# A change to a kernel

A Trainium2 kernel in Tile for eight cores. Each change is traced through the code before it is run; then its result is given, and at the end why.

## The inputs

The reference program's inputs, by name, type and shape, before any split over the cores:

~~~text
L0_attn_x: bfloat16 [8, 512, 128]
L0_ffn_gate_weight: bfloat16 [64, 128]
L0_ffn_e_bias: bfloat16 [64]
L0_ffn_w1: bfloat16 [64, 64, 128]
L0_ffn_w2: bfloat16 [64, 128, 64]
L0_ffn_w3: bfloat16 [64, 64, 128]
L0_ffn_shared_gate: bfloat16 [128, 128]
L0_ffn_shared_up: bfloat16 [128, 128]
L0_ffn_shared_down: bfloat16 [128, 128]
~~~

## The kernel

This version passes the check below.

~~~python
import ml_dtypes
import numpy as np
import concourse.bass as bass
from concourse import mybir
BF = mybir.dt.bfloat16
FP16 = mybir.dt.float16
F32 = mybir.dt.float32
ACT = mybir.ActivationFunctionType
ALU = mybir.AluOpType
AX = mybir.AxisListType
GROUPS = [list(range(8))]
def input_shard_spec():
    a = ("core_a", "core_b", "hbm")
    return {
        "L0_attn_x": (a, None, None),
        "L0_ffn_w1": (a, None, None),
        "L0_ffn_w2": (a, None, None),
        "L0_ffn_w3": (a, None, None),
    }
def kernel(tc, ins, outs):
    nc = tc.nc
    x, gate, ebias = ins["L0_attn_x"], ins["L0_ffn_gate_weight"], ins["L0_ffn_e_bias"]
    w1, w2, w3 = ins["L0_ffn_w1"], ins["L0_ffn_w2"], ins["L0_ffn_w3"]
    sg, su, sd = ins["L0_ffn_shared_gate"], ins["L0_ffn_shared_up"], ins["L0_ffn_shared_down"]
    out = outs[0]
    bf = ml_dtypes.bfloat16
    ident = np.eye(128, dtype=np.float32)
    p = np.arange(128)
    before = (p[:, None] < p[None, :]).astype(np.float32)
    cb_np = np.concatenate([before] * 3 + [before + ident] * 4, axis=1).astype(bf)
    tiny = np.broadcast_to(-(np.arange(64) + 1) * 1e-20, (128, 64)).astype(np.float32)
    hmask = (p[:, None] // 8 == np.arange(16)[None, :]).astype(np.float32)
    ca_np = np.concatenate([ident.astype(bf), hmask.view(bf), hmask.astype(bf)], axis=1)
    cf_np = np.concatenate([tiny, ident], axis=1).astype(np.float32)
    lt_np = -(np.arange(9)[None, :] < np.arange(8)[:, None]).astype(np.float32)
    lt_np[:, 8] = 128.5
    ca_d = nc.inline_tensor(ca_np, name="ca_tab")
    cb_d = nc.inline_tensor(cb_np, name="cb_tab")
    cf_d = nc.inline_tensor(cf_np, name="cf_tab")
    lt_d = nc.inline_tensor(lt_np, name="lt_tab")
    wk_d = [nc.dram_tensor(f"wk_dram{t}", [2, 32, 256], BF) for t in range(2)]
    xh_d = nc.dram_tensor("xh_dram", [16, 512, 8], BF)
    from contextlib import ExitStack
    BANK = 2048
    with ExitStack() as es:
        cp = es.enter_context(tc.sbuf_pool(name="const", bufs=1))
        wp = es.enter_context(tc.sbuf_pool(name="work", bufs=2))
        fb = es.enter_context(tc.sbuf_pool(name="fb", bufs=1))
        pp = es.enter_context(tc.psum_pool(name="pp", bufs=1))
        def ptile(shape, dt, tag, bank, bufs=1):
            return pp.tile(shape, dt, name=tag, tag=tag, offset=bank * BANK, bufs=bufs)
        def rt(shape, dt=F32):
            return ptile(shape, dt, f"rt{flip[0]}", 7 - flip[0])
        flip = [0]
        nmh = cp.tile([128, 1], F32, name="nmh")
        nc.gpsimd.memset(nmh[:], -0.5)
        euler = cp.tile([128, 1], F32, name="euler")
        nc.gpsimd.memset(euler[:], float(np.e))
        zero = cp.tile([128, 512], BF, name="zero")
        nc.vector.memset(zero[:], 0.0)
        def warm(n, width=512):
            pz = ptile([128, 512], F32, "po", 6)
            for _ in range(n):
                nc.tensor.matmul(pz[:, 0:width], zero[:, 0:128], zero[:, 0:width], start=True, stop=True)
        ones = cp.tile([128, 1], BF, name="ones")
        nc.gpsimd.memset(ones[:], 1.0)
        mean_w = cp.tile([128, 1], BF, name="mean_w")
        nc.gpsimd.memset(mean_w[:], 1.0 / 512)
        xm = cp.tile([128, 4, 16, 128], BF, name="xm")
        nc.vector.memset(xm[:, 0, 8:16], 0.0)
        nc.vector.memset(xm[:, 1], 0.0)
        nc.gpsimd.memset(xm[:, 2:4], 0.0)
        warm(5)
        ca = cp.tile([128, 176], BF, name="ca")
        nc.scalar.dma_start(out=ca[:], in_=ca_d[:, :])
        x_sb = cp.tile([128, 4, 128], BF, name="x_sb")
        nc.sync.dma_start(out=x_sb[:], in_=x[0].rearrange("(p k) d -> p k d", k=4))
        cf = cp.tile([128, 192], F32, name="cf")
        nc.sync.dma_start(out=cf[:], in_=cf_d[:, :])
        idb = ca[:, 0:128]
        hmb = ca[:, 160:176]
        hm = ca[:, 128:160].bitcast(F32)
        tiny_t, idf = cf[:, 0:64], cf[:, 64:192]
        graw = cp.tile([64, 128], BF, name="graw")
        nc.sync.dma_start(out=graw[:], in_=gate[:, :])
        w13raw = cp.tile([128, 2, 4, 128], BF, name="w13raw")
        w2raw = cp.tile([128, 8, 64], BF, name="w2raw")
        nc.sync.dma_start(out=w13raw[:, 0], in_=w1.rearrange("e f h -> (e f) h").rearrange("(q p) h -> p q h", p=128))
        nc.sync.dma_start(out=w13raw[:, 1], in_=w3.rearrange("e f h -> (e f) h").rearrange("(q p) h -> p q h", p=128))
        nc.sync.dma_start(out=w2raw[:], in_=w2.rearrange("e h f -> h e f"))
        xT = cp.tile([128, 512], BF, name="xT")
        pts2 = [ptile([128, 256], BF, "tt", 4, 2) for _ in range(2)]
        for k in range(4):
            nc.tensor.transpose(pts2[k // 2][:, (k % 2) * 128 : (k % 2 + 1) * 128], x_sb[:, k], idb)
        pmu = rt([128, 1])
        for k in range(4):
            nc.tensor.matmul(pmu[:], x_sb[:, k], mean_w[:], start=(k == 0), stop=(k == 3))
        nc.vector.tensor_copy(xT[:, 0:256], pts2[0][:])
        nc.scalar.copy(xT[:, 256:512], pts2[1][:])
        wbc = cp.tile([128, 2, 32, 256], BF, name="wbc")
        spare = wbc[:].rearrange("p t j c -> p (t j c)").rearrange("p (a b) -> p a b", b=512)
        xsq = spare[:, 31]
        nc.scalar.activation(xsq, xT[:], ACT.Square)
        def mask(eng, s, h):
            eng.tensor_scalar(xm[:, s, h], xT[:, s * 128 : (s + 1) * 128], hm[:, h : h + 1], None, ALU.mult)
        for h in list(range(8, 16)) + list(range(8)):
            s0 = 0 if h >= 8 else 1
            nc.sync.dma_start(
                out=xm[8 * h : 8 * h + 8, s0:4, h],
                in_=xT[8 * h : 8 * h + 8, s0 * 128 : 512].rearrange("p (s t) -> p s t", t=128),
            )
        eb_b = cp.tile([128, 64], BF, name="eb_b")
        nc.sync.dma_start(out=eb_b[:], in_=ebias[:].unsqueeze(0).broadcast_to([128, 64]))
        sraw = cp.tile([128, 3, 128], BF, name="sraw")
        nc.sync.dma_start(out=sraw[:, 0], in_=sg[:, :])
        nc.sync.dma_start(out=sraw[:, 1], in_=su[:, :])
        nc.sync.dma_start(out=sraw[:, 2], in_=sd[:, :])
        cb = cp.tile([128, 896], BF, name="cb")
        nc.sync.dma_start(out=cb[:], in_=cb_d[:, 0:896])
        ust = cb[:, 0:896]
        pid = nc.sync.partition_id()
        lt = cp.tile([64, 9], F32, name="lt")
        nc.sync.dma_start(out=lt[:], in_=lt_d[bass.ds(pid, 1), :].broadcast_to([64, 9]))
        for h in range(2):
            mask(nc.vector, 0, h)
        warm(2)
        musum = cp.tile([128, 1], F32, name="musum")
        muf = cp.tile([128, 16], F32, name="muf")
        mub = cp.tile([128, 2, 16], BF, name="mub")
        nc.vector.tensor_copy(musum[:], pmu[:])
        nc.vector.tensor_scalar(muf[:], hm, musum[:], None, ALU.mult)
        nc.vector.tensor_copy(mub[:, 0], muf[:])
        nc.vector.tensor_tensor(mub[:, 1], muf[:], mub[:, 0], ALU.subtract)
        mu2 = cp.tile([128, 16], BF, name="mu2")
        nc.gpsimd.tensor_tensor(mu2[:], mub[:, 0], mub[:, 0], ALU.mult)
        for h in range(2, 8):
            mask(nc.vector, 0, h)
        scr = spare[:, 24:30].bitcast(F32).rearrange("p (c a) b -> p c (a b)", a=2)
        sco, prd, slow = scr[:, 0], scr[:, 1], scr[:, 2].rearrange("p (s d) -> p s d", s=4)
        bad = cp.tile([128, 64], BF, name="bad")
        badr = cp.tile([128, 1], BF, name="badr")
        c156 = cp.tile([128, 128], BF, name="c156")
        nc.gpsimd.memset(c156[:], 156.0)
        flag = cp.tile([128, 1], mybir.dt.int32, name="flag")
        nc.gpsimd.memset(slow, 0.0)
        mone = cp.tile([128, 1], F32, name="mone")
        nc.gpsimd.memset(mone[:], -1.0)
        def range_check(pnrm):
            for k in range(4):
                nc.tensor.matmul(pnrm[:, k], xsq[:, k * 128 : (k + 1) * 128], hmb, start=True, stop=False)
                nc.tensor.matmul(pnrm[:, k], c156[:], mu2[:], start=False, stop=True)
            nc.vector.tensor_scalar(bad[:], pnrm[:].rearrange("p k h -> p (k h)"), 75.0, 0.0, ALU.is_gt, ALU.add, accum_out=badr[:])
        def range_flag():
            pf = rt([128, 1])
            nc.tensor.matmul(pf[:], c156[:], badr[:], start=True, stop=True)
            nc.vector.tensor_copy(flag[:], pf[:])
        def slow_attention():
            rv = nc.gpsimd.value_load(flag[0:1, 0:1], min_val=0, max_val=156 * 128 * 64)
            with tc.If(rv > 0):
                g = nc.gpsimd
                kb = spare[:, 0:8].rearrange("p a (b d) -> p (a b) d", d=8)
                kc = spare[:, 8:24].bitcast(F32).rearrange("p (d a) b -> p d (a b)", a=2)
                def tree(v, n, op):
                    while n > 1:
                        n //= 2
                        if op == ALU.add:
                            g.tensor_tensor(v[..., 0:n], v[..., 0:n], v[..., n : 2 * n], ALU.add)
                        else:
                            g.tensor_tensor(v[..., 0:n], v[..., 0:n], v[..., n : 2 * n], ALU.subtract)
                            g.tensor_scalar(v[..., 0:n], v[..., 0:n], 0.0, None, ALU.max)
                            g.tensor_tensor(v[..., 0:n], v[..., 0:n], v[..., n : 2 * n], ALU.add)
                g.dma_start(out=xh_d.rearrange("h (k p) d -> p k h d", p=128)[:, 0], in_=x_sb[:, 0].rearrange("p (h d) -> p h d", d=8))
                for k in range(1, 4):
                    g.dma_start(out=xh_d.rearrange("h (k p) d -> p k h d", p=128)[:, k], in_=x_sb[:, k].rearrange("p (h d) -> p h d", d=8))
                for h in range(16):
                    g.dma_start(out=kb, in_=xh_d[h : h + 1].broadcast_to([128, 512, 8]))
                    km = fb.tile([128, 8], F32, name="km")
                    g.tensor_copy(kc, kb.rearrange("p k d -> p d k"))
                    tree(kc, 512, ALU.add)
                    g.tensor_scalar(km[:], kc[:, :, 0], 1.0 / 512, None, ALU.mult)
                    g.tensor_tensor(kc, kb.rearrange("p k d -> p d k"), km[:].unsqueeze(2).broadcast_to([128, 8, 512]), ALU.subtract)
                    q = fb.tile([128, 8], F32, name="q")
                    o8 = fb.tile([128, 8], F32, name="o8")
                    for s in range(4):
                        g.tensor_tensor(q[:], x_sb[:, s, h * 8 : h * 8 + 8], km[:], ALU.subtract)
                        g.tensor_scalar(sco, kc[:, 0], q[:, 0:1], None, ALU.mult)
                        for d in range(1, 8):
                            g.tensor_scalar(prd, kc[:, d], q[:, d : d + 1], None, ALU.mult)
                            g.tensor_tensor(sco, sco, prd, ALU.add)
                        g.tensor_copy(prd, sco)
                        tree(prd, 512, ALU.max)
                        g.tensor_scalar(sco, sco, prd[:, 0:1], -87.0, ALU.subtract, ALU.max)
                        g.tensor_tensor(sco, euler[:].broadcast_to([128, 512]), sco, ALU.pow)
                        for d in range(8):
                            g.tensor_tensor(prd, sco, kb[:, :, d], ALU.mult)
                            tree(prd, 512, ALU.add)
                            g.tensor_copy(o8[:, d : d + 1], prd[:, 0:1])
                        tree(sco, 512, ALU.add)
                        g.tensor_tensor(sco[:, 0:1], sco[:, 0:1], mone[:], ALU.pow)
                        g.tensor_scalar(slow[:, s, h * 8 : h * 8 + 8], o8[:], sco[:, 0:1], None, ALU.mult)
        V = cp.tile([128, 64, 9], FP16, name="V")
        ck = cp.tile([128, 64], F32, name="ck")
        PE = {mybir.EngineType.PE}
        def prep_values():
            pkey = rt([128, 4, 16])
            for k in range(4):
                for c in range(2):
                    nc.tensor.matmul(pkey[:, k], xT[:, k * 128 : (k + 1) * 128], mub[:, c], start=(c == 0), stop=(c == 1))
            pnrm = ptile([128, 4, 16], F32, "tt", 4, 2)
            range_check(pnrm)
            ptw = ptile([128, 2, 512], BF, "rt1", 6)
            for m in range(2):
                for q in range(4):
                    nc.tensor.transpose(ptw[:, m, q * 128 : (q + 1) * 128], w13raw[:, m, q], idb)
            nc.vector.tensor_copy(wmine[:, 0:2], ptw[:])
            nc.scalar.activation(ck[:], pkey[:].rearrange("p k h -> p (k h)"), ACT.Exp, scale=-1.0)
            nc.vector.tensor_copy(V[:, :, 8], ck[:])
            nc.vector.tensor_tensor(
                V[:, :, 0:8],
                x_sb[:].rearrange("p k (h d) -> p (k h) d", d=8),
                ck[:].unsqueeze(2).broadcast_to([128, 64, 8]),
                ALU.mult,
            )
        wmine = cp.tile([128, 3, 512], BF, name="wmine")
        wall = cp.tile([128, 8, 3, 512], BF, name="wall")
        sT = cp.tile([128, 3, 128], BF, name="sT")
        gT = cp.tile([128, 64], F32, name="gT")
        ebp = cp.tile([128, 64], F32, name="ebp")
        def prep_weights():
            ptw = rt([128, 512], BF)
            for q in range(4):
                src = w2raw[:].rearrange("p e f -> p (e f)")[:, q * 128 : (q + 1) * 128]
                nc.tensor.transpose(ptw[:, q * 128 : (q + 1) * 128], src, idb)
                if q == 1:
                    yield
            nc.vector.tensor_copy(wmine[:, 2], ptw[:])
            yield
            pts = rt([128, 512], BF)
            for m in range(3):
                nc.tensor.transpose(pts[:, m * 128 : (m + 1) * 128], sraw[:, m], idb)
            nc.tensor.transpose(pts[:, 384:448], graw[:], idb[0:64, 0:64])
            yield
            nc.vector.tensor_copy(sT[:], pts[:, 0:384].rearrange("p (a b) -> p a b", a=3))
            nc.vector.tensor_copy(gT[:], pts[:, 384:448])
            nc.vector.tensor_scalar(ebp[:], eb_b[:], 0.5, None, ALU.add)
            yield
            with tc.collective(replica_groups=GROUPS, shared_outs=[wall[:]], sems=1) as cc:
                (recv,) = cc.sems
                cc.remote_dma_broadcast_einops(
                    wall[:].rearrange("p r m f -> p r (m f)"),
                    wmine[:].rearrange("p m f -> p (m f)"),
                    remote_sem=recv,
                    repeat="R p f -> S p R f",
                )
                yield
                cc.wait_inc(recv, 16, acquire=[wall[:]])
            yield
        x1 = cp.tile([128, 4, 128], F32, name="x1")
        x1T = cp.tile([128, 512], BF, name="x1T")
        Msel = cp.tile([128, 4, 64], BF, name="Msel")
        wTs = cp.tile([64, 512], F32, name="wTs")
        estash = cp.tile([128, 6, 16, 128], BF, name="estash")
        stash_ix = {(1, 0): 0, (2, 0): 1, (3, 0): 2, (2, 1): 3, (3, 1): 4, (3, 2): 5}
        def ln_stats(src):
            st = wp.tile([128, 6], F32, name="st")
            nc.vector.bn_stats(st[:], src)
            return ln_rest(st)
        def ln_rest(st):
            mv = wp.tile([128, 2], F32, name="mv", bufs=3)
            nc.vector.bn_aggr(mv[:], st[:])
            ve = wp.tile([128, 1], F32, name="ve")
            rs = wp.tile([128, 1], F32, name="rs", bufs=3)
            nc.gpsimd.tensor_scalar(ve[:], mv[:, 1:2], 1.0, 1e-5, ALU.mult, ALU.add)
            nc.gpsimd.tensor_tensor(rs[:], ve[:], nmh[:], ALU.pow)
            return mv, rs
        def layernorm(dst, src):
            mv, rs = ln_stats(src)
            nc.vector.tensor_scalar(dst, src, mv[:, 0:1], rs[:], ALU.subtract, ALU.mult)
        units = [(s_, h0, nh) for s_, nh in ((0, 2), (1, 2), (2, 4), (3, 8)) for h0 in range(0, 16, nh)]
        def scores(s, h0, nh):
            nk = 4 - s
            w = nh * 128
            ps = ptile([128, 1024], F32, "S", 0, 2)
            for jj in range(nk):
                for c in range(0, w, 512):
                    c1 = min(w, c + 512)
                    nc.tensor.matmul(
                        ps[:, jj * w + c : jj * w + c1],
                        xT[:, (s + jj) * 128 : (s + jj + 1) * 128],
                        xm[:, s, h0 : h0 + nh].rearrange("p h t -> p (h t)")[:, c:c1],
                        start=True,
                        stop=True,
                    )
            es_t = wp.tile([128, 1024], BF, name="es_t", bufs=5)
            nc.scalar.activation(es_t[:, 0 : nk * w], ps[:, 0 : nk * w], ACT.Exp)
            return es_t
        def keep_transposed(s, h0, nh, es_t):
            nk = 4 - s
            if nk == 1:
                return
            ptt = ptile([128, nk - 1, nh, 128], BF, "tt", 4, 2)
            for jj in range(1, nk):
                for i in range(nh):
                    nc.tensor.transpose(ptt[:, jj - 1, i], es_t[:, (jj * nh + i) * 128 : (jj * nh + i + 1) * 128], idb)
            i0 = stash_ix[(s + 1, s)]
            nc.vector.tensor_copy(estash[:, i0 : i0 + nk - 1, h0 : h0 + nh], ptt[:])
        def pv(s, h0, nh, es_t, po, i0=0, i1=None):
            for i in range(i0, i1 or nh):
                h = h0 + i
                for j in range(4):
                    lhs = (
                        es_t[:, ((j - s) * nh + i) * 128 : ((j - s) * nh + i + 1) * 128]
                        if j >= s
                        else estash[:, stash_ix[(s, j)], h]
                    )
                    nc.tensor.matmul(po[:, h], lhs, V[:, j * 16 + h], start=(j == 0), stop=(j == 3))
        def route(s, po):
            rc = wp.tile([128, 16], F32, name="rc")
            nc.vector.reciprocal(rc[:], po[:, :, 8])
            yield None
            att = wp.tile([128, 128], F32, name="att")
            nc.vector.tensor_tensor(
                att[:].rearrange("p (h d) -> p h d", d=8),
                po[:, :, 0:8],
                rc[:].unsqueeze(2).broadcast_to([128, 16, 8]),
                ALU.mult,
            )
            yield None
            nc.vector.copy_predicated(att[:], flag[:].broadcast_to([128, 128]), slow[:, s])
            yield 0
            ys = wp.tile([128, 128], F32, name="ys", bufs=3)
            nc.vector.tensor_tensor(ys[:], att[:], x_sb[:, s], ALU.add)
            yield None
            st = wp.tile([128, 6], F32, name="st")
            nc.vector.bn_stats(st[:], ys[:])
            yield None
            mv, rs = ln_rest(st)
            yield 1
            nc.vector.tensor_scalar(x1[:, s], ys[:], mv[:, 0:1], rs[:], ALU.subtract, ALU.mult)
            yield 2
            p1 = ptile([128, 128], F32, "gu1", 1) if s == 1 else rt([128, 128])
            nc.tensor.transpose(p1[:], x1[:, s], idf)
            yield 3
            x1Tf = wp.tile([128, 128], F32, name="x1Tf")
            if s == 1:
                nc.vector.tensor_copy(x1T[:, 128:256], p1[:])
                nc.vector.tensor_copy(x1Tf[:], p1[:])
            else:
                nc.scalar.copy(x1Tf[:], p1[:])
            if s == 0:
                nc.scalar.copy(x1T[:, 0:128], p1[:])
            yield 4
            pl = ptile([128, 64], F32, "gu3", 3) if s == 1 else rt([128, 64])
            nc.tensor.matmul(pl[:], x1Tf[:], gT[:], start=True, stop=True)
            th = wp.tile([128, 64], F32, name="th", bufs=4)
            nc.scalar.activation(th[:], pl[:], ACT.Tanh, scale=0.5)
            yield 5
            sc = wp.tile([128, 64], F32, name="sc", bufs=4)
            nc.gpsimd.tensor_scalar(sc[:], th[:], 0.5, 0.5, ALU.mult, ALU.add)
            sfc = wp.tile([128, 64], F32, name="sfc", bufs=3)
            nc.vector.scalar_tensor_tensor(sfc[:], th[:], 0.5, ebp[:], ALU.mult, ALU.add)
            yield None
            m8 = wp.tile([128, 8, 8], F32, name="m8")
            for gidx in range(8):
                nc.vector.max(m8[:, gidx], sfc[:, gidx * 8 : (gidx + 1) * 8])
                yield None
            gs = wp.tile([128, 8], F32, name="gs")
            nc.vector.tensor_tensor(gs[:], m8[:, :, 0], m8[:, :, 1], ALU.add)
            yield None
            gm = wp.tile([128, 8], F32, name="gm")
            nc.vector.max(gm[:], gs[:])
            yield 6
            tmp = wp.tile([128, 64], F32, name="tmp", bufs=4)
            nc.vector.scalar_tensor_tensor(
                tmp[:].rearrange("p (a b) -> p a b", b=8),
                gs[:].unsqueeze(2).broadcast_to([128, 8, 8]),
                gm[:, 3:4],
                sfc[:].rearrange("p (a b) -> p a b", b=8),
                ALU.is_ge,
                ALU.mult,
            )
            yield None
            nc.vector.tensor_tensor(tmp[:], tmp[:], tiny_t, ALU.add)
            yield None
            t8 = wp.tile([128, 8], F32, name="t8", bufs=4)
            nc.vector.max(t8[:], tmp[:])
            yield None
            nc.vector.tensor_scalar(Msel[:, s], tmp[:], t8[:, 7:8], None, ALU.is_ge)
            yield 7
            wu = wp.tile([128, 64], F32, name="wu", bufs=4)
            den = wp.tile([128, 1], F32, name="den", bufs=4)
            nc.vector.scalar_tensor_tensor(wu[:], tmp[:], t8[:, 7:8], sc[:], ALU.is_ge, ALU.mult, accum_out=den[:])
            yield None
            nc.vector.tensor_scalar(den[:], den[:], 1e-20, 0.4, ALU.add, ALU.mult)
            yield None
            nc.vector.reciprocal(den[:], den[:])
            yield None
            (nc.gpsimd if s == 0 else nc.vector).tensor_scalar(wu[:], wu[:], den[:], None, ALU.mult)
            yield 8
            if s < 2:
                pwt[s] = rt([64, 2 * s + 1, 128])
            pw = pwt[0][:, 0] if s == 0 else pwt[1][:, s - 1]
            nc.tensor.transpose(pw, wu[:], idf)
            if s >= 2:
                nc.gpsimd.tensor_copy(x1T[:, s * 128 : (s + 1) * 128], x1Tf[:])
            yield 9
            if s < 2:
                nc.scalar.copy(wTs[:, s * 128 : (s + 1) * 128], pw)
            elif s == 3:
                nc.vector.tensor_copy(wTs[:, 256:512], pwt[1][:, 1:3].rearrange("p a b -> p (a b)"))
            yield 10
        def seq(order):
            for b in map(int, order.replace(" ", "")):
                flip[0] = 1 if b in (0, 3) and done[b] < 7 else 0
                got = next(R[b])
                if got is not None:
                    done[b] = got
        done = {}
        pwt = {}
        prs = cp.tile([128, 17, 2, 512], BF, name="prs")
        def wtile(j, m):
            return sT[:, m] if j == 32 else wall[:, j // 4, m, (j % 4) * 128 : (j % 4 + 1) * 128]
        ffn_units = [(q, t) for t in range(2) for q in range(17)]
        gu = {}
        def ffn_mm(k, fill=0):
            q, t = ffn_units[k]
            tok = slice(256 * t, 256 * t + 256)
            n = 2 if q < 16 else 1
            pair = []
            for m in range(2):
                bank = (4 + k % 2 if k < 15 else 4 + (k - 13) % 3 if k < 27 else 4 + (k + 1) % 2) if m == 0 else k % 4 if k < 26 else (k - 26) % 3
                pm = ptile([128, 2, 256], F32, f"gu{bank}", bank)
                for _ in range(fill * m):
                    nc.tensor.matmul(pm[:].rearrange("p a b -> p (a b)"), zero[:, 0:128], zero[:], start=True, stop=True)
                for i in range(n):
                    nc.tensor.matmul(pm[:, i], wtile(2 * q + i, m), x1T[:, tok], start=True, stop=True)
                pair.append(pm)
            gu[k] = pair
        halves = {}
        def ffn_silu(k):
            n = 2 if ffn_units[k][0] < 16 else 1
            sl = wp.tile([128, 2, 256], BF, name="sl", bufs=10)
            nc.scalar.activation(sl[:, 0:n], gu[k][0][:, 0:n], ACT.Silu)
            halves[k] = sl
        def ffn_up(k, kind):
            n = 2 if ffn_units[k][0] < 16 else 1
            pu = gu.pop(k)[1]
            if kind != "D":
                ub = wp.tile([128, 2, 256], BF, name="ub", bufs=8)
                nc.scalar.copy(ub[:, 0:n], pu[:, 0:n])
                pu = ub
            halves[k] = halves[k], pu, kind
        def ffn_act(k, kind):
            ffn_silu(k)
            ffn_up(k, kind)
        def ffn_mul(k):
            q, t = ffn_units[k]
            n = 2 if q < 16 else 1
            sl, pu, kind = halves.pop(k)
            (nc.gpsimd if kind == "P" else nc.vector).tensor_tensor(
                prs[:, q, 0:n, 256 * t : 256 * t + 256], pu[:, 0:n], sl[:, 0:n], ALU.mult
            )
        call = cp.tile([64, 9, 1], F32, name="call")
        nc.gpsimd.memset(call[:, 8], 1.0)
        warm_act = cp.tile([128, 1], F32, name="warm_act")
        pws = prep_weights()
        R = {}
        plan = {
            8: "000", 9: "000", 11: "0", 12: "00", 13: "0", 14: "00000", 15: "00000", 16: "101010", 17: "10101",
            18: "1", 20: "11",
        }
        mixed = {mybir.EngineType.PE, mybir.EngineType.Activation, mybir.EngineType.DVE, mybir.EngineType.Pool}
        with tc.manual_schedule(engines=mixed):
            ets = {0: scores(*units[0])}
            ets[1] = scores(*units[1])
            prep_values()
            po = {}
            for n in range(21):
                if n == 5:
                    slow_attention()
                if n + 2 < len(units):
                    ets[n + 2] = scores(*units[n + 2])
                if n < len(units):
                    keep_transposed(*units[n], ets[n])
                if n > 0:
                    u = units[n - 1]
                    if u[1] == 0:
                        flip[0] = u[0] % 2
                        po[u[0]] = ptile([128, 16, 9], F32, f"po{flip[0]}", 6 + flip[0])
                    pv(*u, ets.pop(n - 1), po[u[0]])
                    if n == 1:
                        range_flag()
                    for _ in range({2: 1, 3: 1, 8: 2, 9: 1, 20: 1}.get(n, 0)):
                        next(pws)
                    if units[n][0] != u[0]:
                        R[u[0]], done[u[0]] = route(u[0], po[u[0]]), -1
                seq(plan.get(n, ""))
            def keep_warm(bank):
                pz = ptile([128, 512], F32, f"gu{bank}", bank)
                nc.tensor.matmul(pz[:], zero[:, 0:128], zero[:], start=True, stop=True)
            def mm(*ks):
                for k in ks:
                    ffn_mm(k)
            flip[0] = 1
            po[3] = ptile([128, 16, 9], F32, "po1", 7)
            R[3], done[3] = route(3, po[3]), -1
            A, M = ffn_act, ffn_mul
            nc.scalar.activation(warm_act[:], nmh[:], ACT.Silu)
            et = ets.pop(20)
            pv(*units[20], et, po[3], 0, 4)
            mm(0)
            seq("1")
            pv(*units[20], et, po[3], 4, 8)
            mm(1)
            pv(*units[21], ets.pop(21), po[3])
            seq("20202020 1 2121")
            A(0, "D")
            M(0)
            seq("3131313")
            mm(2)
            A(1, "P")
            M(1)
            seq("2")
            mm(3)
            mm(4)
            seq("2")
            A(2, "P")
            ffn_silu(3)
            seq("2")
            ffn_up(3, "P")
            mm(5)
            seq("2")
            seq("0")
            ffn_silu(4)
            seq("0")
            seq("313 11111 3 1 2")
            seq("3")
            seq("3")
            ffn_up(4, "P")
            mm(6)
            seq("3")
            keep_warm(3)
            M(2)
            M(3)
            A(5, "P")
            seq("21212222 22 22 3 2323323323 33")
            pc = ptile([64, 512], F32, "po", 6)
            def cumsum(s):
                nc.tensor.matmul(pc[:], Msel[:, s], ust[:, 384 - 128 * s : 896 - 128 * s], start=(s == 0), stop=(s == 3))
            mm(7)
            A(6, "C")
            M(4)
            seq("31313131 33")
            mm(8)
            cumsum(0)
            cumsum(1)
            A(7, "C")
            mm(9)
            A(8, "P")
            pn = ptile([64, 1], F32, "rt0", 7)
            for s in range(4):
                nc.tensor.matmul(pn[:], Msel[:, s], ones[:], start=(s == 0), stop=(s == 3))
            cmine = cp.tile([64, 1], F32, name="cmine")
            M(6)
            nc.vector.tensor_copy(cmine[:], pn[:])
            with tc.collective(replica_groups=GROUPS, shared_outs=[call[:, 0:8]], sems=1) as cc:
                (recv,) = cc.sems
                cc.remote_dma_broadcast_einops(call[:, 0:8], cmine[:], remote_sem=recv, repeat="R p f -> S p R f")
                M(5)
                seq("23232323")
                mm(10)
                seq("1")
                cumsum(2)
                cumsum(3)
                A(9, "P")
                seq("1")
                mm(11)
                seq("23")
                M(7)
                M(8)
                M(9)
                A(10, "D")
                cc.wait_inc(recv, 16, acquire=[call[:, 0:8]])
            cl = cp.tile([64, 9], F32, name="cl")
            thr = cp.tile([64, 1], F32, name="thr")
            nc.vector.scalar_tensor_tensor(
                cl[:], call[:].rearrange("p r f -> p (r f)"), 1.0, lt[:], ALU.mult, ALU.mult, accum_out=thr[:]
            )
            wk = cp.tile([64, 512], BF, name="wk")
            for t in range(2):
                tok = slice(256 * t, 256 * t + 256)
                if t == 1:
                    seq("23")
                nc.vector.scalar_tensor_tensor(wk[:, tok], pc[:, tok], thr[:], wTs[:, tok], ALU.is_le, ALU.mult)
                nc.sync.dma_start(out=wk_d[t].rearrange("h j c -> j h c"), in_=wk[:, tok])
            M(10)
            for t in range(2):
                for q0, q1 in ((0, 2), (2, 5), (5, 8), (8, 12), (12, 16)):
                    nc.sync.dma_start(
                        out=wbc[:, t, 2 * q0 : 2 * q1],
                        in_=wk_d[t][:, 2 * q0 : 2 * q1].unsqueeze(1).broadcast_to([2, 64, 2 * (q1 - q0), 256]),
                    )
            fin = cp.tile([128, 4, 128], BF, name="fin")
            every = cp.tile([128, 2, 8, 2, 128], BF, name="every")
            def weigh(q, t, pool):
                tok = slice(256 * t, 256 * t + 256)
                (nc.gpsimd if pool else nc.vector).tensor_tensor(
                    prs[:, q, :, tok], prs[:, q, :, tok], wbc[:, t, 2 * q : 2 * q + 2], ALU.mult
                )
            def open_acc(blocks, bank):
                acc = ptile([128, len(blocks), 128], F32, f"pacc{bank}", bank)
                for n, b in enumerate(blocks):
                    nc.tensor.matmul(acc[:, n], x1T[:, 128 * b : 128 * b + 128], idb, start=(n == 0), stop=False, skip_group_check=True)
                return acc
            def ffn_out(q, t, blocks, acc, last=False):
                for i in range(2 if q < 16 else 1):
                    for n, s in enumerate(blocks):
                        lhs = prs[:, q, i, 256 * t + s * 128 : 256 * t + (s + 1) * 128]
                        nc.tensor.matmul(acc[:, n], lhs, wtile(2 * q + i, 2), start=False, stop=last, skip_group_check=True)
            def finish(acc, blocks):
                k = len(blocks)
                mv2 = wp.tile([128, 2, 2], F32, name="mv2")
                st2 = wp.tile([128, 2, 6], F32, name="st2")
                for i in range(k):
                    nc.vector.bn_stats(st2[:, i], acc[:, i])
                for i in range(k):
                    nc.vector.bn_aggr(mv2[:, i], st2[:, i])
                rs2 = wp.tile([128, 2], F32, name="rs2")
                if k == 1:
                    nc.scalar.activation(rs2[:, 0:1], mv2[:, 0, 1:2], ACT.Sqrt, bias=eps[:])
                else:
                    nc.gpsimd.tensor_scalar(rs2[:], mv2[:, :, 1], 1.0, 1e-5, ALU.mult, ALU.add)
                    nc.gpsimd.tensor_scalar(nb2[:], mv2[:, :, 0], -1.0, None, ALU.mult)
                    nc.gpsimd.tensor_tensor(rs2[:], rs2[:], nmh[:].broadcast_to([128, 2]), ALU.pow)
                    nc.gpsimd.tensor_tensor(nb2[:], nb2[:], rs2[:], ALU.mult)
                return acc, blocks, mv2, rs2
            def normalise(part):
                acc, blocks, mv2, rs2 = part
                if len(blocks) == 1:
                    nc.vector.reciprocal(rs2[:, 0:1], rs2[:, 0:1])
                for i, b in enumerate(blocks):
                    if len(blocks) == 2:
                        nc.scalar.activation(fin[:, b], acc[:, i], ACT.Identity, bias=nb2[:, i : i + 1], scale=rs2[:, i : i + 1])
                        continue
                    nc.vector.tensor_scalar(fin[:, b], acc[:, i], mv2[:, i, 0:1], rs2[:, i : i + 1], ALU.subtract, ALU.mult)
            def send(cc, b0, n, sem):
                cc.remote_dma_broadcast_einops(
                    every[:, b0 // 2, :, b0 % 2 : b0 % 2 + n].rearrange("p r b d -> p r (b d)"),
                    fin[:, b0 : b0 + n].rearrange("p b d -> p (b d)"),
                    remote_sem=sem,
                    repeat="R p f -> S p R f",
                )
            def store(t, eng):
                eng.dma_start(
                    out=out.rearrange("r (p k) d -> p r k d", k=4)[:, :, 2 * t : 2 * t + 2], in_=every[:, t]
                )
            nb2 = cp.tile([128, 2], F32, name="nb2")
            eps = cp.tile([128, 1], F32, name="eps")
            nc.gpsimd.memset(eps[:], 1e-5)
            jobs = [(q, t) for t in range(2) for q in range(16)]
            accs = {}
            made = [0]
            due, ready3 = [], []
            clock = {True: 0.0, False: 0.0}
            left = {0: 16, 2: 16}
            def job(pool):
                if made[0] < 30:
                    q, t = jobs[made[0]]
                    weigh(q, t, pool)
                    clock[pool] = max(clock[pool], clock[False] - 0.4, 0.39 * made[0] + 0.2) + (1.11 if pool else 0.34)
                    made[0] += 1
                    due.append((clock[pool], q, t))
            def outs(upto, most=99, upto3=None):
                due.sort()
                while due and due[0][0] <= upto and most > 0:
                    most -= 1
                    at, q, t = due.pop(0)
                    if t == 0:
                        if 0 not in accs:
                            accs[0] = open_acc((0, 1), 7)
                            ffn_out(16, 0, (0, 1), accs[0])
                        left[0] -= 1
                        ffn_out(q, 0, (0, 1), accs[0], left[0] == 0)
                    else:
                        if 2 not in accs:
                            accs[2] = open_acc((2,), 6)
                            accs[3] = open_acc((3,), 3)
                        left[2] -= 1
                        ffn_out(q, 1, (0,), accs[2])
                        ready3.append((at, q))
                while ready3 and ready3[0][0] <= (upto if upto3 is None else upto3):
                    ffn_out(ready3.pop(0)[1], 1, (1,), accs[3])
            start = 19
            part = None
            wait = 0
            kinds = "PDDDDPD" + "DCDCDCCCCCCCCCCC"
            with ExitStack() as late:
                def advance():
                    nonlocal part, wait, cc
                    if part is not None and wait == 0:
                        normalise(part)
                        cc = late.enter_context(tc.collective(replica_groups=GROUPS, shared_outs=[every[:, 0]], sems=1))
                        send(cc, 0, 2, cc.sems[0])
                        part, wait = None, -1
                    if wait > 0:
                        wait -= 1
                    if part is None and wait == 0 and left[0] == 0:
                        part, wait = finish(accs[0], (0, 1)), 3
                for k in range(11, 34):
                    u = k - start
                    if k + 1 < 34:
                        mm(k + 1)
                    A(k, kinds[k - 11])
                    M(k)
                    if u >= 0:
                        clock[False] += 0.34 if kinds[k - 11] == "C" else 0.6
                        if (u % 3 != 2 or u > 7) and made[0] < 27:
                            job(True)
                        job(False)
                        if u % 3 == 2:
                            job(False)
                        outs(clock[False] - 0.7, 1 if u < 6 else 2)
                    advance()
                while wait >= 0 and left[0] == 0:
                    advance()
                nc.scalar.activation(warm_act[:], eps[:], ACT.Sqrt)
                shared = [True]
                def add_shared():
                    if 2 in accs and shared.pop():
                        ffn_out(16, 1, (0,), accs[2])
                        ffn_out(16, 1, (1,), accs[3])
                    shared.append(False)
                while made[0] < 30:
                    job(False)
                    outs(clock[False] - 0.7)
                    advance()
                    add_shared()
                for n in range(2):
                    for q in (14, 15):
                        tok = slice(256 + 128 * n, 384 + 128 * n)
                        nc.vector.tensor_tensor(
                            prs[:, q, :, tok], prs[:, q, :, tok], wbc[:, 1, 2 * q : 2 * q + 2, 128 * n : 128 * n + 128], ALU.mult
                        )
                add_shared()
                while wait >= 0:
                    outs(1e9, 2, clock[False] - 1)
                    advance()
                outs(1e9, 99, -1)
                for q in (14, 15):
                    ffn_out(q, 1, (0,), accs[2])
                outs(1e9)
                for q in (14, 15):
                    ffn_out(q, 1, (1,), accs[3])
                cc.wait_inc(cc.sems[0], 16, acquire=[every[:, 0]])
            with tc.collective(replica_groups=GROUPS, shared_outs=[every[:, 1]], sems=1) as cc:
                st2 = [wp.tile([128, 6], F32, name=f"st_{b}") for b in (2, 3)]
                mv2 = [wp.tile([128, 2], F32, name=f"mv_{b}") for b in (2, 3)]
                rs2 = [wp.tile([128, 1], F32, name=f"rs_{b}") for b in (2, 3)]
                nc.vector.bn_stats(st2[0][:], accs[2][:, 0])
                nc.vector.bn_aggr(mv2[0][:], st2[0][:])
                nc.scalar.activation(rs2[0][:], mv2[0][:, 1:2], ACT.Sqrt, bias=eps[:])
                nc.vector.reciprocal(rs2[0][:], rs2[0][:])
                nc.vector.scalar_tensor_tensor(nb2[:, 0:1], mv2[0][:, 0:1], -1.0, rs2[0][:], ALU.mult, ALU.mult)
                nc.scalar.activation(fin[:, 2], accs[2][:, 0], ACT.Identity, bias=nb2[:, 0:1], scale=rs2[0][:])
                send(cc, 2, 1, cc.sems[0])
                nc.vector.bn_stats(st2[1][:], accs[3][:, 0])
                nc.vector.bn_aggr(mv2[1][:], st2[1][:])
                nc.scalar.activation(rs2[1][:], mv2[1][:, 1:2], ACT.Sqrt, bias=eps[:])
                nc.vector.reciprocal(rs2[1][:], rs2[1][:])
                nc.vector.tensor_scalar(fin[:, 3], accs[3][:, 0], mv2[1][:, 0:1], rs2[1][:], ALU.subtract, ALU.mult)
                send(cc, 3, 1, cc.sems[0])
                nc.scalar.copy(warm_act[:], fin[:, 3, 0:1])
                store(0, nc.scalar)
                cc.wait_inc(cc.sems[0], 32, acquire=[every[:, 1]])
            store(1, nc.sync)
~~~

## The check

Each version is built for the chip and then run in the instruction-level simulator with its race detector on. The run must end, and the outputs must be finite and agree with the reference within bounds. A version can fail by a data race, a semaphore race, a deadlock, NaN or inf, wrong values, a read of memory that it has not written, or a refusal by the build. The simulator fills memory that was never written with NaN and refuses most reads of bytes that still belong to an earlier tile. Tile gives a tile its slot at its first write; tiles of one tag take their slots in the order in which the code first writes them, while other ready work may be reordered; a deadlock over slots is found when the kernel is built.

## Change 1, to the kernel above

~~~diff
--- before.py
+++ after.py
@@ -227,22 +227,14 @@
         gT = cp.tile([128, 64], F32, name="gT")
         ebp = cp.tile([128, 64], F32, name="ebp")
         def prep_weights():
-            ptw = rt([128, 512], BF)
+            ptw = pp.tile([128, 512], BF, name="ptw2", tag="ptw2", offset=7 * BANK + 1024, bufs=1)
             for q in range(4):
                 src = w2raw[:].rearrange("p e f -> p (e f)")[:, q * 128 : (q + 1) * 128]
                 nc.tensor.transpose(ptw[:, q * 128 : (q + 1) * 128], src, idb)
                 if q == 1:
                     yield
+            yield
             nc.vector.tensor_copy(wmine[:, 2], ptw[:])
-            yield
-            pts = rt([128, 512], BF)
-            for m in range(3):
-                nc.tensor.transpose(pts[:, m * 128 : (m + 1) * 128], sraw[:, m], idb)
-            nc.tensor.transpose(pts[:, 384:448], graw[:], idb[0:64, 0:64])
-            yield
-            nc.vector.tensor_copy(sT[:], pts[:, 0:384].rearrange("p (a b) -> p a b", a=3))
-            nc.vector.tensor_copy(gT[:], pts[:, 384:448])
-            nc.vector.tensor_scalar(ebp[:], eb_b[:], 0.5, None, ALU.add)
             yield
             with tc.collective(replica_groups=GROUPS, shared_outs=[wall[:]], sems=1) as cc:
                 (recv,) = cc.sems
@@ -252,8 +244,19 @@
                     remote_sem=recv,
                     repeat="R p f -> S p R f",
                 )
-                yield
+                yield from prep_shared()
                 cc.wait_inc(recv, 16, acquire=[wall[:]])
+            yield
+        def prep_shared():
+            pts = pp.tile([128, 512], BF, name="pts6", tag="pts6", offset=6 * BANK + 1024, bufs=1)
+            for m in range(3):
+                nc.tensor.transpose(pts[:, m * 128 : (m + 1) * 128], sraw[:, m], idb)
+            nc.tensor.transpose(pts[:, 384:448], graw[:], idb[0:64, 0:64])
+            yield
+            nc.vector.tensor_copy(gT[:], pts[:, 384:448])
+            nc.vector.tensor_scalar(ebp[:], eb_b[:], 0.5, None, ALU.add)
+            yield
+            nc.vector.tensor_copy(sT[:], pts[:, 0:384].rearrange("p (a b) -> p a b", a=3))
             yield
         x1 = cp.tile([128, 4, 128], F32, name="x1")
         x1T = cp.tile([128, 512], BF, name="x1T")
@@ -482,6 +485,8 @@
                     ets[n + 2] = scores(*units[n + 2])
                 if n < len(units):
                     keep_transposed(*units[n], ets[n])
+                if n < 2:
+                    next(pws)
                 if n > 0:
                     u = units[n - 1]
                     if u[1] == 0:
@@ -490,7 +495,7 @@
                     pv(*u, ets.pop(n - 1), po[u[0]])
                     if n == 1:
                         range_flag()
-                    for _ in range({2: 1, 3: 1, 8: 2, 9: 1, 20: 1}.get(n, 0)):
+                    for _ in range({2: 1, 9: 1, 12: 2, 15: 1, 20: 1}.get(n, 0)):
                         next(pws)
                     if units[n][0] != u[0]:
                         R[u[0]], done[u[0]] = route(u[0], po[u[0]]), -1
~~~

### Trace

1. The diff, hunk by hunk.
 - `prep_weights`: `ptw` moves from `rt` (tag rt0 or rt1, offset at a bank start) to its own tag `ptw2`, at `7 * BANK + 1024`, [128,512] BF, 1 KiB per partition. A `yield` is added before the copy to `wmine[:, 2]`. The shared and gate transposes leave.
 - The collective: the `yield` between send and wait becomes `yield from prep_shared()`.
 - `prep_shared`, new: tag `pts6` at `6 * BANK + 1024`, four transposes, then copies to `gT`, `ebp` and `sT`, with three yields.
 - Main loop: `if n < 2: next(pws)` before the pv block.
 - The step table becomes `{2: 1, 9: 1, 12: 2, 15: 1, 20: 1}`.

2. The bytes of `ptw2`. The offset is 7·2048 + 1024 = 15360, and 512·2 = 1024 bytes end at 16384, the end of the 16 KiB partition. The tile lies in one bank. Bank 7 also holds `rt0` and `po1`, both starting at 14336. While `ptw2` is live the others there are `pkey` (4·16·4 = 256 bytes), `pf` (4 bytes) and later `po1` (576 bytes), all below 15360. The bytes do not overlap. How the builder pads a tile with an explicit offset is not printed, so no verdict is drawn from it.

3. The bytes of `pts6`. The offset is 13312, ending at 14336, the end of bank 6. `po0` is [128,16,9] F32, 576 bytes from 12288, disjoint. `ptw` in `prep_values` is [128,2,512] BF under tag `rt1`, 2048 bytes, the whole of bank 6. Its reader is `nc.vector.tensor_copy(wmine[:, 0:2], ptw[:])`, traced before the loop, and the `pts6` write comes at n = 9. The overlap is therefore with an earlier tile whose accesses are tracked by address or by tag, which the printed lines do not show; nothing newer reads it.

4. Can a transpose clear the bits of an open accumulation in the same bank? The Trainium skill's PSUM page states that a transpose of 2-byte elements clears the bank's bits whatever its flag.
 - In bank 7 at n = 0 and n = 1, the `pkey` groups have been issued in `prep_values`, with `stop` on c = 1, before any `ptw2` transpose. `range_flag` comes after the n = 1 transposes, with `start=True`.
 - In bank 6 at n = 9, unit 8 is (1,0,2), so `pv` writes `po1` in bank 7; the `po0` groups ended at n = 8.
 - Each `po` group also runs its j = 0..3 matmuls consecutively, and the transposes are issued between whole `pv` calls. MATMULs start and complete in program order. No open group is cut.

5. Operands of the new code. The transposes read `w2raw`, `sraw` and `graw`, all filled by DMAs in the opening part, with `idb` of the same dtype. The transposes of `sraw` write three [128,128] blocks, and `graw` [64,128] gives [128,64] at columns 384:448, with the identity cut to 64 by 64. Output dtype BF equals input dtype. The copies read PSUM on the Vector engine into SBUF, which is legal. `ebp` reads `eb_b`, loaded earlier.

6. First use of what moved. `gT` and `ebp` are written at the first `next` of n = 12. Is `gT` read earlier? The plan gives block 0 three steps at n = 8, three at 9, one at 11, two at 12, one at 13 and five at 14. Route's steps are: 1 reciprocal, 2 att, 3 copy_predicated, 4 ys, 5 bn_stats, 6 ln_rest, 7 x1, 8 p1, 9 x1Tf, 10 `pl` with `gT`. Steps 8 and 9 fall at n = 12 and step 10 at n = 13. `seq` at n = 12 also follows both `next` calls. The write is traced before the read. `sT` is first read by the feed-forward matmuls, after the loop.

7. The collective's scope. It opens at n = 9 with the send. `wmine[:, 2]` was written at n = 2, and `wmine[:, 0:2]` in `prep_values`, so every byte the send reads has a writer. `cc.wait_inc(recv, 16, ...)` keeps its count of 16 with one broadcast, and `wall` is first used after the loop.

8. The generator's count. The yields of the changed `prep_weights`, in order:
 - Y1 at q == 1;
 - Y2 after the q loop;
 - Y3 after the copy to `wmine[:, 2]`;
 - Y4 in `prep_shared` after the transposes;
 - Y5 after `ebp`;
 - Y6 after `sT`;
 - Y7 after `cc.wait_inc` and the end of the `with`.
 That is seven yields, after which the function body ends.

9. The calls. The loop is `for n in range(21)`, so n runs 0 to 20.
 - n = 0, from `if n < 2`: call 1 reaches Y1.
 - n = 1: call 2 reaches Y2.
 - n = 2, table: call 3 reaches Y3.
 - n = 9: call 4 sends, transposes, reaches Y4.
 - n = 12: calls 5 and 6 reach Y5 and Y6.
 - n = 15: call 7 does `wait_inc`, leaves the collective, reaches Y7.
 - n = 20: call 8 resumes after Y7, where nothing is left.
 Is the pattern the same before the change? The old body has six yields (q == 1, the copy, the transposes, the copies, the send, the end), and the old table 1 + 1 + 2 + 1 + 1 = 6 calls, so the old call at n = 20 lands on the final yield. The two counts matched there. They now differ: 8 calls against 7 yields.

10. Does anything absorb call 8? The line is the bare `next(pws)`, with no default value and no `try`. In `for _ in range(...)` the exception arises in the loop body, not in the iterator, so the `for` does not swallow it. `kernel` itself is an ordinary function with no `yield`, so `StopIteration` leaves `kernel` as an exception. The enclosing `with` blocks are pools and `manual_schedule`; none is shown suppressing exceptions. n = 20 is reached on every trace, since `po` and `units` have entries for it: `units` holds 8 + 8 + 4 + 2 = 22, and `units[20]` exists.

11. Weighing. The memory and ordering places in steps 2 to 7 show no certain fault, though the sub-bank offsets beside `rt0`, `po0` and `rt1` remain unseen builder behaviour. The count in step 9 is certain and data-independent, and it is met while the kernel is being traced, before scheduling or simulation. The forecast is that construction stops with an exception at n = 20, so no program is built, which falls under the build refusing the kernel.

Verdict before the run: the build refuses it (chance of passing: 4 in 100).

### Result

The version was refused by the build.

~~~text
AssertionError: offset=15360 for "ptw2" in pool "pp" must be at least 0 and a multiple of 2048, the PSUM bank size
~~~

## Trying a fix

The build refuses offset=15360 for "ptw2": `7 * BANK + 1024` is 7.5 banks of 2048. `pts6`, at 13312, repeats the slip. Both need bank starts with ordered lifetimes. Bank 7 as `rt0` suits `ptw` after `pkey`, but `pf` of `range_flag` at n = 1 would precede the DVE copy at n = 2: `pf` waits for that copy, and the `flag` copy ahead of it in DVE order waits for `pf`. So `range_flag` is moved behind that copy. Bank 6 as `rt1` suits `pts` from n = 9: `po0` is last read at n = 8, and both copies at n = 12 precede the `seq` that writes `p1`. Trace step 9's eight calls against seven yields also need mending; dropping call 15 leaves `wait_inc` at n = 20, as before the change.

~~~diff
--- before.py
+++ after.py
@@ -228,5 +228,5 @@
         ebp = cp.tile([128, 64], F32, name="ebp")
         def prep_weights():
-            ptw = pp.tile([128, 512], BF, name="ptw2", tag="ptw2", offset=7 * BANK + 1024, bufs=1)
+            ptw = ptile([128, 512], BF, "rt0", 7)
             for q in range(4):
                 src = w2raw[:].rearrange("p e f -> p (e f)")[:, q * 128 : (q + 1) * 128]
@@ -249,5 +249,5 @@
             yield
         def prep_shared():
-            pts = pp.tile([128, 512], BF, name="pts6", tag="pts6", offset=6 * BANK + 1024, bufs=1)
+            pts = ptile([128, 512], BF, "rt1", 6)
             for m in range(3):
                 nc.tensor.transpose(pts[:, m * 128 : (m + 1) * 128], sraw[:, m], idb)
@@ -494,8 +494,8 @@
                         po[u[0]] = ptile([128, 16, 9], F32, f"po{flip[0]}", 6 + flip[0])
                     pv(*u, ets.pop(n - 1), po[u[0]])
-                    if n == 1:
+                    for _ in range({2: 1, 9: 1, 12: 2, 20: 1}.get(n, 0)):
+                        next(pws)
+                    if n == 2:
                         range_flag()
-                    for _ in range({2: 1, 9: 1, 12: 2, 15: 1, 20: 1}.get(n, 0)):
-                        next(pws)
                     if units[n][0] != u[0]:
                         R[u[0]], done[u[0]] = route(u[0], po[u[0]]), -1
~~~

Both tiles now start at bank starts, 14336 and 12288. Seven calls meet seven yields. In bank 7 the order is `pkey`, `ptw`, `pf`, `po1`; in bank 6 it is `po0`, `pts`, `p1`, with each last read traced before the next first write. `flag` is still written before `slow_attention` at n = 5. The risk left is an unseen wait between engines in the manual schedule, or a hidden rule on the collective held open around the new steps; both look small. Chance of passing: 88 in 100.

The patched version passed the check.

The run confirms that the two bank starts, the later `range_flag` and seven calls build and pass together; the patched version was not run on a chip. No run tested one hunk alone, so neither the deadlock predicted for `pf` at n = 1 nor the exception at n = 20 is proven. The patch cures the fault for the check. It gives up the half-bank layout: `pf` now waits for the copy at n = 2, and `pts` for the last reads of `po0`.

## Why change 1 failed

The message gives the rule: an explicit PSUM offset must be a bank start, however free the bytes behind it are. The passing kernel was protected because every PSUM tile went through `ptile`, whose `offset=bank * BANK` is always a bank start. The second fault's rule is Python's: a bare `next` on a finished generator raises `StopIteration`; before the change, six calls met six yields.

On a chip. The build refuses this version, so no program exists and nothing reaches a chip.

The trace in hindsight. The forecast was right. The outcome was reached by a wrong cause: step 10's `StopIteration` at n = 20, where the build in fact stopped on the offset of `ptw2`.

Step 11 is false where it says steps 2 to 7 "show no certain fault": 15360 and 13312 are not multiples of 2048. Its "construction stops with an exception at n = 20" is false too: the refusal comes at n = 0, at the first `next(pws)`. Step 10's "n = 20 is reached on every trace" is false for the same reason. Step 2 computed 15360, and step 11 left the builder's handling of sub-bank offsets open; the message settles that doubt.

The second fault holds on recount: 7 yields against 2 + 6 = 8 calls and a bare `next(pws)`. It was not run by itself. The patched version does not have it: two calls from `if n < 2` and five from its table make 2 + 5 = 7.

To carry over. When a change gives a PSUM tile its own explicit offset, check that the offset is a multiple of the 2048-byte bank; disjoint bytes within a bank do not suffice. When yields move in a hand-stepped generator, recount them against every `next`.
